# A change to a kernel

A Trainium2 kernel in Tile for eight cores. Each change is traced through the code before it is run; then its result is given, and at the end why.

## The inputs

From the reference program:

~~~python
kernel_name = 'mk_prb_d1_jaxref_r4_ad87c6'
~~~

The reference program's inputs, by name, type and shape, before any split over the cores:

~~~text
L0_attn_x: bfloat16 [2, 2048, 256]
L0_attn_slope_rate: bfloat16 [8, 1, 1]
L0_attn_qkvu_w: bfloat16 [1024, 256]
L0_attn_qkvu_b: bfloat16 [1024]
L0_attn_out_w: bfloat16 [256, 256]
L0_attn_out_b: bfloat16 [256]
L0_attn_theta: bfloat16 [8, 1, 32]
L0_ffn_w_router: bfloat16 [256, 8]
L0_ffn_w1: bfloat16 [8, 256, 1024]
L0_ffn_b1: bfloat16 [8, 1024]
L0_ffn_w2: bfloat16 [8, 1024, 256]
L0_ffn_b2: bfloat16 [8, 256]
~~~

## The kernel

This version passes the check below.

~~~python
import contextlib
import numpy as np
import ml_dtypes
from concourse import bass, mybir
from concourse.libnrt import CoreAddress, get_dma_mask_from_physical, logical_to_physical_core_id
ACT = mybir.ActivationFunctionType
ALU = mybir.AluOpType
AX = mybir.AxisListType
F32 = mybir.dt.float32
BF16 = mybir.dt.bfloat16
F16 = mybir.dt.float16
I32 = mybir.dt.int32
GROUPS = [list(range(8))]
TWO_PI = 6.283185
HALF_PI = 1.5707963
MAGIC = 12582912.0
CAP = 96
CP = CAP + 2
NP = 512 + CAP
def input_shard_spec():
    return {"L0_attn_x": ("core_a", ("core_b", "hbm"), None)}
def _consts():
    p = np.arange(128)
    cb = np.concatenate(
        [
            np.eye(128),
            p[:, None] < p[None, :],
            np.ones((128, 128)),
            p[None, :] >= p[:, None],
            (p[:, None] // 32) == (p[None, :] // 32),
        ],
        axis=1,
    ).astype(ml_dtypes.bfloat16)
    cs = np.zeros((128, 88), np.float32)
    cs[:, 0:8] = np.arange(8)[None, :] - 8
    cs[:, 8:12] = p[:, None] + 128 * np.arange(4)[None, :]
    cs[:, 12:16] = (p[:, None] // 32) == np.arange(4)[None, :]
    e = np.arange(8)
    cs[:, 16:80] = (e[None, :] < e[:, None]).astype(np.float32).reshape(1, 64)
    cs[:, 80:88] = np.arange(8)[None, :]
    cf = np.zeros((8, 128, 17), np.float32)
    for c in range(8):
        cf[c, :, 0] = (c % 4) * 512
        for r in range(8):
            cf[c, :, 1 + r] = (r // 4) == (c // 4)
            cf[c, :, 9 + r] = (r // 4) == (c // 4) and r < c
    return cb, cs, cf.reshape(8 * 128, 17)
def kernel(tc, ins, outs):
    nc = tc.nc
    x = ins["L0_attn_x"]
    out = outs[0]
    cb_np, cs_np, cf_np = _consts()
    cb_d = nc.inline_tensor(cb_np, name="const_bf16")
    cs_d = nc.inline_tensor(cs_np, name="const_f32")
    cf_d = nc.inline_tensor(cf_np, name="const_core")
    with (
        tc.sbuf_pool(name="cst", bufs=1) as cst,
        tc.sbuf_pool(name="wrk", bufs=3) as wrk,
        tc.psum_pool(name="ps", bufs=7) as ps,
        tc.psum_pool(name="acc", bufs=1) as accp,
    ):
        def bank(dtype=F32, cols=512, name="bank"):
            return ps.tile([128, cols], dtype, name=name, tag="bank")
        with tc.manual_schedule(
            engines={mybir.EngineType.PE, mybir.EngineType.Activation, mybir.EngineType.DVE, mybir.EngineType.Pool}
        ):
            posi = cst.tile([128, 512], F32, name="posi")
            nc.gpsimd.iota(posi[:], [[1, 512]], base=0, channel_multiplier=0, allow_small_or_imprecise_dtypes=True)
            warm = cst.tile([128, 512], BF16, name="warm")
            nc.vector.memset(warm[:], 0.0)
            epsb = cst.tile([128, 1], F32, name="epsb")
            nc.vector.memset(epsb[:], 1e-5)
            eps6 = cst.tile([128, 1], F32, name="eps6")
            nc.vector.memset(eps6[:], 1e-6)
            hpi = cst.tile([128, 1], F32, name="hpi")
            nc.vector.memset(hpi[:], HALF_PI)
            x_sb = cst.tile([128, 4, 256], BF16, name="x_sb")
            nc.sync.dma_start(out=x_sb[:], in_=x[0].rearrange("(i p) c -> p i c", p=128))
            pida = nc.scalar.partition_id()
            cf = cst.tile([128, 17], F32, name="cf")
            nc.scalar.dma_start(out=cf[:], in_=cf_d[bass.ds(pida * 128, 128), :])
            theta = cst.tile([128, 2], BF16, name="theta")
            with nc.allow_non_contiguous_dma(reason="256 theta values, one per partition"):
                nc.sync.dma_start(
                    out=theta[:],
                    in_=ins["L0_attn_theta"].rearrange("h o d -> (h o d)").rearrange("(r c) -> c r", c=128),
                )
            cb = cst.tile([128, 640], BF16, name="cb")
            nc.sync.dma_start(out=cb[:], in_=cb_d[:, :])
            wq = cst.tile([128, 8, 256], BF16, name="wq")
            wq_src = ins["L0_attn_qkvu_w"].rearrange("(j p) c -> p j c", p=128)
            nc.sync.dma_start(out=wq[:, 2:6], in_=wq_src[:, 2:6])
            wr = cst.tile([128, 2, 8], BF16, name="wr")
            nc.sync.dma_start(out=wr[:], in_=ins["L0_ffn_w_router"].rearrange("(k p) e -> p k e", p=128))
            dummy = cst.tile([128, 1], F32, name="dummy")
            nc.scalar.activation(dummy[:], epsb[:], ACT.Sqrt)
            nc.sync.dma_start(out=wq[:, 0:2], in_=wq_src[:, 0:2])
            slope = cst.tile([128, 8], BF16, name="slope")
            nc.sync.dma_start(
                out=slope[:], in_=ins["L0_attn_slope_rate"].rearrange("h a b -> (a b) h").to_broadcast([128, 8])
            )
            cs_ = cst.tile([128, 88], F32, name="cs_")
            nc.sync.dma_start(out=cs_[:], in_=cs_d[:, :])
            nc.sync.dma_start(out=wq[:, 6:8], in_=wq_src[:, 6:8])
            rows = cst.tile([88, 128], BF16, name="rows")
            nc.gpsimd.dma_start(out=rows[64:72, :], in_=ins["L0_attn_qkvu_b"].rearrange("(r c) -> r c", c=128))
            nc.gpsimd.dma_start(out=rows[0:64, :], in_=ins["L0_ffn_b1"].rearrange("e (f c) -> (e f) c", c=128))
            nc.gpsimd.dma_start(out=rows[72:88, :], in_=ins["L0_ffn_b2"].rearrange("e (f c) -> (e f) c", c=128))
            queued = []
            def stream(out, in_):
                dma = nc.sync.dma_start(out=out, in_=in_)
                if len(queued) >= 3:
                    tc.add_manual_dep(
                        dma.ins,
                        queued[-3].ins.name,
                        mybir.DependencyInfo(mybir.DependencyClass.Sync, mybir.DependencyReason.DATA),
                        reason="short DMA queue",
                    )
                queued.append(dma)
            w1 = []
            w2 = []
            wo = cst.tile([128, 2, 256], BF16, name="wo")
            bv = cst.tile([128, 256], BF16, name="bv")
            bo = cst.tile([128, 256], BF16, name="bo")
            for e in range(8):
                a = cst.tile([128, 2, 1024], BF16, name=f"w1_{e}")
                stream(out=a[:], in_=ins["L0_ffn_w1"][e].rearrange("(k p) f -> p k f", p=128))
                if e == 0:
                    nc.sync.dma_start(
                        out=bv[:], in_=ins["L0_attn_qkvu_b"][512:768].unsqueeze(0).to_broadcast([128, 256])
                    )
                b = cst.tile([128, 8, 256], BF16, name=f"w2_{e}")
                stream(out=b[:], in_=ins["L0_ffn_w2"][e].rearrange("(k p) c -> p k c", p=128))
                w1.append(a)
                w2.append(b)
                if e == 1:
                    stream(out=wo[:], in_=ins["L0_attn_out_w"].rearrange("(j p) c -> p j c", p=128))
                    nc.sync.dma_start(out=bo[:], in_=ins["L0_attn_out_b"][:].unsqueeze(0).to_broadcast([128, 256]))
            ident = cb[:, 0:128]
            strictu = cb[:, 128:256]
            ones = cb[:, 256:384]
            tri = cb[:, 384:512]
            bd = cb[:, 512:640]
            iota16 = cst.tile([128, 512], F16, name="iota16")
            nc.gpsimd.iota(iota16[:], [[1, 512]], base=0, channel_multiplier=0, allow_small_or_imprecise_dtypes=True)
            ebase = cst.tile([128, 8], F32, name="ebase")
            nc.gpsimd.memset(ebase[:], float(np.float32(np.e)))
            S = accp.tile([128, 4, 128], F32, name="S")
            def warmup(n):
                for _ in range(n):
                    nc.tensor.matmul(
                        S[:].rearrange("p q c -> p (q c)"), warm[:, 0:128], warm[:], start=True, stop=True
                    )
            warmup(6)
            nc.scalar.activation(posi[:], posi[:], ACT.Identity, bias=cf[:, 0:1])
            thp = cst.tile([128, 2], F32, name="thp")
            nc.gpsimd.tensor_scalar(thp[:], theta[:], float(1.0 / (2 * np.pi)), None, ALU.mult)
            us = []
            ts = []
            for a in range(2):
                u = cst.tile([128, 512], F32, name=f"ang_u{a}")
                nc.gpsimd.tensor_scalar(u[:], posi[:], thp[:, a : a + 1], 0.0, ALU.mult, ALU.add)
                us.append(u)
                t = cst.tile([128, 512], F32, name=f"ang_t{a}")
                nc.gpsimd.tensor_scalar(t[:], posi[:], thp[:, a : a + 1], MAGIC, ALU.mult, ALU.add)
                ts.append(t)
            XG = cst.tile([128, 2, NP], BF16, name="XG")
            nc.gpsimd.memset(XG[:, :, 512:NP], 0.0)
            em1 = cst.tile([128, 8], F32, name="em1")
            nc.gpsimd.tensor_tensor(em1[:], ebase[:], slope[:], ALU.pow)
            nc.gpsimd.tensor_scalar(em1[:], em1[:], -1.0, None, ALU.add)
            em1x = cst.tile([128, 2, 4], F32, name="em1x")
            nc.gpsimd.tensor_tensor(
                em1x[:],
                em1[:].rearrange("p (a j) -> p a j", a=2),
                cs_[:, 12:16].unsqueeze(1).to_broadcast([128, 2, 4]),
                ALU.mult,
            )
            maskE = cst.tile([128, 4, 2, 128], BF16, name="maskE")
            def head_mask(h):
                nc.gpsimd.tensor_scalar(maskE[:, h % 4, h // 4, :], tri, em1[:, h : h + 1], None, ALU.mult)
            for h in (0, 4, 1, 5, 2, 6):
                head_mask(h)
            YT = cst.tile([128, 2, NP], BF16, name="YT")
            base = cst.tile([128, 4, 128], BF16, name="base")
            id16 = cst.tile([128, 128], F16, name="id16")
            Sall = cst.tile([128, 8, 128], BF16, name="Sall")
            state_exchange = contextlib.ExitStack()
            cc = state_exchange.enter_context(
                tc.collective(replica_groups=GROUPS, shared_outs=[Sall[:]], sems=1)
            )
            st = cst.tile([128, 4, 6], F32, name="st")
            mv = cst.tile([128, 4, 2], F32, name="mv")
            for i in range(4):
                nc.vector.bn_stats(st[:, i, :], x_sb[:, i, :])
            for i in range(4):
                nc.vector.bn_aggr(mv[:, i, :], st[:, i, :])
            xT = cst.tile([128, 2, 512], BF16, name="xT")
            xTb = []
            for k in range(2):
                b = bank(BF16, 512)
                for i in range(4):
                    nc.tensor.transpose(b[:, i * 128 : (i + 1) * 128], x_sb[:, i, k * 128 : (k + 1) * 128], ident)
                xTb.append(b)
            nc.scalar.copy(xT[:, 0, :], xTb[0][:])
            nc.vector.tensor_copy(xT[:, 1, :], xTb[1][:])
            wT = cst.tile([128, 2, 1024], BF16, name="wT")
            def weight_group(g, eng=None):
                b = bank(BF16, 512)
                for q in range(4):
                    j, k = 2 * g + q % 2, q // 2
                    nc.tensor.transpose(b[:, q * 128 : (q + 1) * 128], wq[:, j, k * 128 : (k + 1) * 128], ident)
                if eng is None:
                    return b
                eng(wT[:, :, g * 256 : (g + 1) * 256], b[:].rearrange("p (k o) -> p k o", k=2))
            warmup(1)
            wg1 = weight_group(1)
            rstd = cst.tile([128, 4], F32, name="rstd")
            nc.scalar.activation(rstd[:], mv[:, :, 1], ACT.Sqrt, bias=epsb[:])
            nc.scalar.activation(dummy[:], epsb[:], ACT.Silu)
            nc.vector.reciprocal(rstd[:], rstd[:])
            lg = bank(F32, 512, name="lg")
            for i in range(4):
                for k in range(2):
                    nc.tensor.matmul(
                        lg[:, i * 8 : (i + 1) * 8], xT[:, k, i * 128 : (i + 1) * 128], wr[:, k, :], start=k == 0, stop=k == 1
                    )
            for k in range(2):
                nc.tensor.matmul(lg[:, 32:40], ones, wr[:, k, :], start=k == 0, stop=k == 1)
            pt = bank(BF16, 128)
            nc.tensor.transpose(pt[:, 0:88], rows[:], ident[0:88, 0:88])
            cols = cst.tile([128, 88], F32, name="cols")
            nc.scalar.copy(cols[:], pt[:, 0:88])
            nc.scalar.copy(wT[:, :, 256:512], wg1[:].rearrange("p (k o) -> p k o", k=2))
            xn = cst.tile([128, 4, 256], BF16, name="xn")
            lgs = cst.tile([128, 8], F32, name="lgs")
            L = cst.tile([128, 4, 8], F32, name="L")
            mx = cst.tile([128, 4], F32, name="mx")
            d = cst.tile([128, 4, 8], F32, name="d")
            eq = cst.tile([128, 4, 8], F32, name="eq")
            sel = cst.tile([128, 4], F32, name="sel")
            mask = cst.tile([128, 4, 8], BF16, name="mask")
            below = cst.tile([128, 4, 8], BF16, name="below")
            eidb = cs_[:, 0:8].unsqueeze(1).to_broadcast([128, 4, 8])
            def normed(i):
                nc.vector.tensor_scalar(
                    xn[:, i, :], x_sb[:, i, :], mv[:, i, 0:1], rstd[:, i : i + 1], ALU.subtract, ALU.mult
                )
            normed(0)
            nc.vector.tensor_copy(lgs[:], lg[:, 32:40])
            normed(1)
            nc.vector.tensor_tensor(
                L[:], lgs[:].unsqueeze(1).to_broadcast([128, 4, 8]), mv[:, :, 0:1].to_broadcast([128, 4, 8]), ALU.mult
            )
            normed(2)
            nc.vector.tensor_tensor(L[:], lg[:, 0:32].rearrange("p (i e) -> p i e", e=8), L[:], ALU.subtract)
            normed(3)
            nc.vector.tensor_reduce(mx[:], L[:], AX.X, ALU.max)
            nc.vector.tensor_tensor(d[:], L[:], mx[:].unsqueeze(2).to_broadcast([128, 4, 8]), ALU.subtract)
            nc.vector.scalar_tensor_tensor(eq[:], d[:], 0.0, eidb, ALU.is_ge, ALU.mult)
            warmup(3)
            xnT = cst.tile([128, 2, 512], BF16, name="xnT")
            xb = [bank(BF16, 512) for k in range(2)]
            for i in range(4):
                for k in range(2):
                    nc.tensor.transpose(xb[k][:, i * 128 : (i + 1) * 128], xn[:, i, k * 128 : (k + 1) * 128], ident)
            nc.vector.tensor_reduce(sel[:], eq[:], AX.X, ALU.min)
            nc.vector.tensor_copy(xnT[:, 0, :], xb[0][:])
            nc.vector.tensor_tensor(mask[:], eidb, sel[:].unsqueeze(2).to_broadcast([128, 4, 8]), ALU.is_equal)
            nc.vector.tensor_tensor(below[:], eidb, sel[:].unsqueeze(2).to_broadcast([128, 4, 8]), ALU.is_gt)
            nc.scalar.copy(xnT[:, 1, :], xb[1][:])
            qT = cst.tile([128, 2, 512], BF16, name="qT")
            kT = cst.tile([128, 2, 512], BF16, name="kT")
            uT = cst.tile([128, 2, 512], BF16, name="uT")
            KR = cst.tile([128, 2, 2, 512], BF16, name="KR")
            QR = cst.tile([128, 2, 2, 512], BF16, name="QR")
            sn = cst.tile([128, 2, 512], BF16, name="sn")
            cs = cst.tile([128, 2, 512], BF16, name="cs")
            V = cst.tile([128, 4, 256], BF16, name="V")
            def project(dst, j, a, func):
                b = bank()
                for k in range(2):
                    nc.tensor.matmul(
                        b[:], wT[:, k, (j + a) * 128 : (j + a + 1) * 128], xnT[:, k, :], start=k == 0, stop=k == 1
                    )
                nc.scalar.activation(dst[:, a, :], b[:], func, bias=cols[:, 64 + j + a : 65 + j + a])
            def reduced(a):
                t = ts[a]
                f = ts[a]
                nc.vector.scalar_tensor_tensor(f[:], t[:], MAGIC, us[a][:], ALU.subtract, ALU.subtract)
                return f
            def sincos(a, f):
                g = us[a]
                if a:
                    nc.vector.tensor_scalar(
                        g[:].bitcast(I32), f[:].bitcast(I32), 0x7FFFFFFF, None, ALU.bitwise_and
                    )
                nc.scalar.activation(sn[:, a, :], f[:], ACT.Sin, scale=TWO_PI)
                if not a:
                    nc.scalar.activation(g[:], f[:], ACT.Abs)
                nc.scalar.activation(cs[:, a, :], g[:], ACT.Sin, bias=hpi[:], scale=-TWO_PI)
            def vbank(i2):
                b = bank()
                for i in range(2):
                    for k in range(2):
                        nc.tensor.matmul(
                            b[:, i * 256 : (i + 1) * 256],
                            xnT[:, k, (2 * i2 + i) * 128 : (2 * i2 + i + 1) * 128],
                            wT[:, k, 512:768],
                            start=k == 0,
                            stop=k == 1,
                        )
                return b
            def vout(i2, b):
                nc.vector.tensor_tensor(
                    V[:, 2 * i2 : 2 * i2 + 2, :],
                    b[:].rearrange("p (i c) -> p i c", i=2),
                    bv[:].unsqueeze(1).to_broadcast([128, 2, 256]),
                    ALU.add,
                )
            def rotate(dst, src, a, s, eng=None):
                (eng or nc.vector).tensor_tensor(dst[:, a, s, :], src[:, a, :], (sn if s else cs)[:, a, :], ALU.mult)
            warmup(1)
            project(kT, 2, 0, ACT.Silu)
            rk = bank(F32, 512, name="rk")
            for jj in range(4):
                nc.tensor.matmul(rk[:, 32:40], ones, below[:, jj, :], start=jj == 0, stop=jj == 3)
            for jj in range(4):
                nc.tensor.matmul(
                    rk[:, 0:32],
                    ones,
                    below[:, jj, :].unsqueeze(1).to_broadcast([128, 4, 8]),
                    start=jj == 0,
                    stop=False,
                    skip_group_check=True,
                )
            for i in range(4):
                for jj in range(i + 1):
                    nc.tensor.matmul(
                        rk[:, i * 8 : (i + 1) * 8],
                        strictu if jj == i else ones,
                        mask[:, jj, :],
                        start=False,
                        stop=jj == i,
                        skip_group_check=True,
                    )
            project(kT, 2, 1, ACT.Silu)
            weight_group(0, nc.scalar.copy)
            f0 = reduced(0)
            rm = cst.tile([128, 4, 8], F32, name="rm")
            nc.vector.tensor_tensor(rm[:], rk[:, 0:32].rearrange("p (i e) -> p i e", e=8), mask[:], ALU.mult)
            slot = cst.tile([128, 4], F32, name="slot")
            nc.vector.tensor_reduce(slot[:], rm[:], AX.X, ALU.add)
            offi = cst.tile([128, 8], I32, name="offi")
            nc.vector.tensor_copy(offi[:], rk[:, 32:40])
            G = cst.tile([128, 4, 512], BF16, name="G")
            for i in range(4):
                nc.vector.tensor_scalar(G[:, i, :], iota16[:], slot[:, i : i + 1], None, ALU.is_equal)
            weight_group(2, nc.scalar.copy)
            sincos(0, f0)
            f1 = reduced(1)
            xgb = [bank(name=f"xg{k}") for k in range(2)]
            for i in range(4):
                for k in range(2):
                    nc.tensor.matmul(
                        xgb[k][:], xn[:, i, k * 128 : (k + 1) * 128], G[:, i, :], start=i == 0, stop=i == 3
                    )
            nc.vector.tensor_copy(XG[:, 0, 0:512], xgb[0][:])
            nc.scalar.copy(XG[:, 1, 0:512], xgb[1][:])
            v0 = vbank(0)
            project(qT, 0, 0, ACT.Silu)
            project(qT, 0, 1, ACT.Silu)
            sincos(1, f1)
            v1 = vbank(1)
            em1p = cst.tile([128, 2], F32, name="em1p")
            nc.vector.tensor_reduce(em1p[:], em1x[:], AX.X, ALU.add)
            for s in (1, 0):
                rotate(KR, kT, 0, s)
            vout(0, v0)
            slot16 = cst.tile([128, 4], F16, name="slot16")
            nc.vector.tensor_copy(slot16[:], slot[:])
            negb = cst.tile([128, 64], F32, name="negb")
            nc.vector.tensor_scalar(negb[:], cols[:, 0:64], -1.0, None, ALU.mult)
            hTb = []
            for r in range(3):
                t = cst.tile([128, 8, CP], BF16, name=f"hT{r}")
                nc.vector.memset(t[:, :, CAP : CAP + 1], 0.0)
                hTb.append(t)
            XE = []
            offr = {}
            def window_at(e):
                offr[e] = nc.values_load(
                    offi[0:1, e : e + 1],
                    engines=[mybir.EngineType.Pool],
                    min_val=0,
                    max_val=512,
                    skip_runtime_bounds_check_because="a prefix sum of the counts of 512 tokens",
                )
            def window(e):
                t = cst.tile([128, 2, CAP], BF16, name=f"XE{e}")
                nc.gpsimd.tensor_copy(t[:], XG[:, :, bass.ds(offr[e], CAP)])
                XE.append(t)
            def layer1(e):
                hT = hTb[e % 3]
                for g in range(2):
                    hb = bank(cols=4 * CAP)
                    for f in range(4):
                        ft = g * 4 + f
                        for k in range(2):
                            nc.tensor.matmul(
                                hb[:, f * CAP : (f + 1) * CAP],
                                w1[e][:, k, ft * 128 : (ft + 1) * 128],
                                XE[e][:, k, :],
                                start=k == 0,
                                stop=k == 1,
                            )
                    if g == 0:
                        for f in range(4):
                            nc.scalar.activation(
                                hT[:, f, 0:CAP],
                                hb[:, f * CAP : (f + 1) * CAP],
                                ACT.Relu,
                                bias=cols[:, e * 8 + f : e * 8 + f + 1],
                            )
                    else:
                        nc.vector.tensor_copy(hT[:, 4:8, CAP], cols[:, e * 8 + 4 : e * 8 + 8])
                        nc.vector.tensor_tensor(
                            hT[:, 4:8, 0:CAP],
                            hb[:].rearrange("p (f n) -> p f n", f=4),
                            negb[:, e * 8 + 4 : e * 8 + 8].unsqueeze(2).to_broadcast([128, 4, CAP]),
                            ALU.max,
                        )
            yes = []
            def layer2(e, on_act=False):
                hT = hTb[e % 3]
                yb = bank(cols=2 * CP, name="yb")
                for c in range(2):
                    for ft in range(8):
                        nc.tensor.matmul(
                            yb[:, c * CP : c * CP + CAP + 1],
                            w2[e][:, ft, c * 128 : (c + 1) * 128],
                            hT[:, ft, 0 : CAP + 1],
                            start=ft == 0,
                            stop=ft == 7,
                        )
                yv = yb[:].rearrange("p (c n) -> p c n", c=2)
                yc = wrk.tile([128, 2], F32, name="yc", bufs=2)
                nc.vector.tensor_tensor(yc[:], yv[:, :, CAP], cols[:, 72 + 2 * e : 74 + 2 * e], ALU.add)
                last = e == 7
                if last:
                    place = nc.values_load(
                        offi[0:1, e : e + 1],
                        engines=[mybir.EngineType.DVE],
                        min_val=0,
                        max_val=512,
                        skip_runtime_bounds_check_because="a prefix sum of the counts of 512 tokens",
                    )
                    dst = YT[:, :, bass.ds(place, CAP)]
                else:
                    ye = cst.tile([128, 2, CAP], BF16, name=f"ye{e}")
                    dst = ye[:]
                    yes.append(ye)
                if on_act:
                    for c in range(2):
                        nc.scalar.activation(dst[:, c, :], yv[:, c, 0:CAP], ACT.Identity, bias=yc[:, c : c + 1])
                else:
                    nc.vector.tensor_tensor(
                        dst, yv[:, :, 0:CAP], yc[:].unsqueeze(2).to_broadcast([128, 2, CAP]), ALU.add
                    )
            def place_rows(e):
                nc.gpsimd.tensor_copy(YT[:, :, bass.ds(offr[e], CAP)], yes[e][:])
            for e in range(4):
                window_at(e)
            for e in range(3):
                window(e)
            bdm = cst.tile([128, 2, 128], BF16, name="bdm")
            for a in range(2):
                nc.gpsimd.tensor_scalar(bdm[:, a, :], bd, em1p[:, a : a + 1], None, ALU.mult)
            window(3)
            for e in range(4, 8):
                window_at(e)
                window(e)
            for h in (3, 7):
                head_mask(h)
            for s in (1, 0):
                rotate(QR, qT, 1, s, nc.gpsimd)
            nc.gpsimd.memset(base[:], 0.0)
            nc.gpsimd.tensor_copy(id16[:], ident)
            kt = cst.tile([128, 4, 4, 128], BF16, name="kt")
            def ktrans(i, eng):
                b = bank(BF16, 512)
                for q in range(4):
                    nc.tensor.transpose(b[:, q * 128 : (q + 1) * 128], KR[:, q // 2, q % 2, i * 128 : (i + 1) * 128], ident)
                eng(kt[:, i].rearrange("p q c -> p (q c)"), b[:])
            Ac = cst.tile([128, 3, 4, 128], BF16, name="Ac")
            def state_step(i):
                for q in range(4):
                    nc.tensor.matmul(
                        S[:, q, :],
                        kt[:, i, q, :],
                        V[:, i, (q // 2) * 128 : (q // 2) * 128 + 128],
                        start=i == 0 and q == 0,
                        stop=True,
                        skip_group_check=True,
                    )
                if i < 3:
                    nc.vector.tensor_tensor(
                        Ac[:, i].rearrange("p (a s) c -> p a s c", a=2),
                        S[:].rearrange("p (a s) c -> p a s c", a=2),
                        bdm[:].unsqueeze(2).to_broadcast([128, 2, 2, 128]),
                        ALU.mult,
                    )
            layer1(0)
            for s in (1, 0):
                rotate(KR, kT, 1, s)
            vout(1, v1)
            layer1(1)
            ktrans(0, nc.scalar.copy)
            ktrans(1, nc.scalar.copy)
            layer2(0)
            ktrans(2, nc.scalar.copy)
            ktrans(3, nc.scalar.copy)
            state_step(0)
            layer1(2)
            state_step(1)
            layer2(1, True)
            state_step(2)
            layer1(3)
            state_step(3)
            Sm = cst.tile([128, 4, 32], BF16, name="Sm")
            for j in range(4):
                nc.vector.tensor_copy(
                    Sm[32 * j : 32 * j + 32], S[32 * j : 32 * j + 32, :, 32 * j : 32 * j + 32]
                )
            for s in (1, 0):
                rotate(QR, qT, 0, s)
            (recv,) = cc.sems
            inc = cc.remote_dma_broadcast_einops(
                Sall[:], Sm[:].rearrange("p q c -> p (q c)"), remote_sem=recv, repeat="R p f -> S p R f"
            )
            nc.gpsimd.tensor_tensor(d[:], d[:], rstd[:].unsqueeze(2).to_broadcast([128, 4, 8]), ALU.mult)
            xo = cst.tile([128, 4, 256], F32, name="xo")
            for i in range(4):
                nc.gpsimd.tensor_tensor(xo[:, i, :], x_sb[:, i, :], bo[:], ALU.add)
            Em = cst.tile([128, 4, 4, 2, 128], BF16, name="Em")
            def energies(c2):
                eb = [bank(name=f"eb{j}") for j in range(4)]
                for c in range(2):
                    for a in range(2):
                        for s in range(2):
                            for j in range(4):
                                i = 2 * c2 + c
                                sl = slice(i * 128, (i + 1) * 128)
                                pp = slice(32 * j, 32 * j + 32)
                                o = (c * 2 + a) * 128
                                nc.tensor.matmul(
                                    eb[j][:, o : o + 128], KR[pp, a, s, sl], QR[pp, a, s, sl], start=s == 0, stop=s == 1
                                )
                for j in range(4):
                    nc.vector.tensor_tensor(
                        Em[:, j, 2 * c2 : 2 * c2 + 2],
                        eb[j][:].rearrange("p (c a n) -> p c a n", c=2, a=2),
                        maskE[:, j].unsqueeze(1).to_broadcast([128, 2, 2, 128]),
                        ALU.mult,
                    )
            sr = bank(F32, 512, name="sr")
            for i in range(4):
                nc.tensor.matmul(
                    sr[:, i * 128 : (i + 1) * 128],
                    slot16[:, i : i + 1].to_broadcast([128, 128]),
                    id16[:],
                    start=True,
                    stop=True,
                )
            srow = cst.tile([128, 512], F16, name="srow")
            nc.scalar.copy(srow[:], sr[:])
            weight_group(3, nc.scalar.copy)
            layer2(2, True)
            energies(0)
            th = cst.tile([128, 4, 8], F32, name="th")
            woT = cst.tile([128, 2, 256], BF16, name="woT")
            b = bank(BF16, 512)
            for q in range(4):
                j, k = q % 2, q // 2
                nc.tensor.transpose(b[:, q * 128 : (q + 1) * 128], wo[:, j, k * 128 : (k + 1) * 128], ident)
            nc.scalar.copy(woT[:], b[:].rearrange("p (k o) -> p k o", k=2))
            layer1(4)
            project(uT, 6, 0, ACT.Identity)
            project(uT, 6, 1, ACT.Identity)
            layer2(3, True)
            nc.scalar.activation(th[:], d[:], ACT.Tanh, scale=0.5)
            energies(1)
            cc.wait_inc(recv, inc, acquire=[Sall[:]])
            state_exchange.close()
            mine = [cst.tile([128, 256], BF16, name=f"mine{i}") for i in range(4)]
            every = [cst.tile([128, 8, 256], BF16, name=f"every{i}") for i in range(4)]
            out_exchange = contextlib.ExitStack()
            cc = out_exchange.enter_context(
                tc.collective(replica_groups=GROUPS, shared_outs=[t[:] for t in every], sems=4)
            )
            coef = cst.tile([128, 8, 2], F32, name="coef")
            nc.gpsimd.tensor_tensor(
                coef[:],
                cf[:, 9:17].unsqueeze(2).to_broadcast([128, 8, 2]),
                em1p[:].unsqueeze(1).to_broadcast([128, 8, 2]),
                ALU.mult,
            )
            nc.gpsimd.tensor_tensor(coef[:], coef[:], cf[:, 1:9].unsqueeze(2).to_broadcast([128, 8, 2]), ALU.add)
            prod = cst.tile([128, 8, 4, 32], F32, name="prod")
            nc.gpsimd.tensor_tensor(
                prod[:].rearrange("p r (a s) c -> p (r a) (s c)", a=2),
                Sall[:].rearrange("p r (a f) -> p (r a) f", a=2),
                coef[:].rearrange("p r a -> p (r a)").unsqueeze(2).to_broadcast([128, 16, 64]),
                ALU.mult,
            )
            layer1(5)
            bs = cst.tile([128, 128], F32, name="bs")
            nc.vector.tensor_reduce(bs[:], prod[:].rearrange("p r q c -> p (q c) r"), AX.X, ALU.add)
            for j in range(4):
                nc.gpsimd.tensor_copy(
                    base[32 * j : 32 * j + 32, :, 32 * j : 32 * j + 32],
                    bs[32 * j : 32 * j + 32].rearrange("p (q c) -> p q c", q=4),
                )
            layer2(4, True)
            for e in range(5):
                place_rows(e)
            GT = cst.tile([128, 4, 512], BF16, name="GT")
            for s in range(4):
                nc.vector.tensor_scalar(GT[:, s, :], srow[:], cs_[:, 8 + s : 9 + s], None, ALU.is_equal)
            for i in range(3):
                nc.vector.tensor_tensor(Ac[:, i], Ac[:, i], base[:], ALU.add)
            yT = cst.tile([128, 4, 2, 128], BF16, name="yT")
            sq = cst.tile([128, 4, 2, 128], BF16, name="sq")
            ra = cst.tile([128, 4], F32, name="ra")
            t1 = cst.tile([128, 4, 256], F32, name="t1")
            def attention(i):
                sl = slice(i * 128, (i + 1) * 128)
                ob = bank(cols=256, name="ob")
                before = Ac[:, i - 1] if i else base
                for a in range(2):
                    oa = ob[:, a * 128 : (a + 1) * 128]
                    for j in range(4):
                        nc.tensor.matmul(
                            ob[32 * j : 32 * j + 32, a * 128 : (a + 1) * 128],
                            V[:, i, a * 128 + 32 * j : a * 128 + 32 * j + 32],
                            Em[:, j, i, a, :],
                            start=a == 0,
                            stop=True,
                            skip_group_check=True,
                        )
                    for s in range(2):
                        nc.tensor.matmul(
                            oa, before[:, a * 2 + s, :], QR[:, a, s, sl], start=False, stop=True, skip_group_check=True
                        )
                ov = ob[:].rearrange("p (a n) -> p a n", a=2)
                nc.scalar.activation(sq[:, i], ov, ACT.Square)
                nc.vector.tensor_tensor(yT[:, i], ov, uT[:, :, sl], ALU.mult)
            def project_out(i):
                pb = bank(name="pb")
                for a in range(2):
                    nc.tensor.matmul(pb[:, 256:257], sq[:, i, a, :], ones[:, 0:1], start=a == 0, stop=a == 1)
                for a in range(2):
                    nc.tensor.matmul(pb[:, 0:256], yT[:, i, a, :], woT[:, a, :], start=a == 0, stop=a == 1)
                return pb
            def residual(i, pb):
                nc.scalar.activation(ra[:, i : i + 1], pb[:, 256:257], ACT.Sqrt, bias=eps6[:], scale=1.0 / 256)
                nc.vector.reciprocal(ra[:, i : i + 1], ra[:, i : i + 1])
                nc.vector.scalar_tensor_tensor(
                    t1[:, i, :], pb[:, 0:256], ra[:, i : i + 1], xo[:, i, :], ALU.mult, ALU.add
                )
            layer1(6)
            layer2(5, True)
            place_rows(5)
            nc.scalar.activation(dummy[:], epsb[:], ACT.Sqrt)
            layer1(7)
            attention(0)
            attention(1)
            layer2(6, True)
            place_rows(6)
            den = cst.tile([128, 4, 8], F32, name="den")
            nc.vector.tensor_scalar(den[:], th[:], -1.0, 1.0, ALU.mult, ALU.add)
            nc.vector.reciprocal(den[:], den[:])
            nc.vector.scalar_tensor_tensor(th[:], th[:], 1.0, den[:], ALU.add, ALU.mult)
            gate = cst.tile([128, 4], F32, name="gate")
            nc.vector.tensor_reduce(gate[:], th[:], AX.X, ALU.add)
            nc.vector.reciprocal(gate[:], gate[:])
            pb0 = project_out(0)
            layer2(7)
            residual(0, pb0)
            pb1 = project_out(1)
            attention(2)
            Y = cst.tile([128, 4, 256], BF16, name="Y")
            for s in range(4):
                b = bank(BF16, 256)
                for c in range(2):
                    nc.tensor.transpose(b[:, c * 128 : (c + 1) * 128], YT[:, c, s * 128 : (s + 1) * 128], ident)
                (nc.scalar.copy if s % 2 else nc.vector.tensor_copy)(Y[:, s, :], b[:])
            def finish(i):
                mo = bank(name="mo")
                for s in range(4):
                    nc.tensor.matmul(
                        mo[:, 0:256], GT[:, s, i * 128 : (i + 1) * 128], Y[:, s, :], start=s == 0, stop=s == 3
                    )
                nc.vector.scalar_tensor_tensor(
                    mine[i][:], mo[:, 0:256], gate[:, i : i + 1], t1[:, i, :], ALU.mult, ALU.add
                )
            finish(0)
            residual(1, pb1)
            attention(3)
            finish(1)
            pb2 = project_out(2)
            residual(2, pb2)
            finish(2)
            pb3 = project_out(3)
            residual(3, pb3)
            finish(3)
            with out_exchange:
                for arm in tc.SwitchCoreId([mybir.EngineType.Pool], n=256):
                    rank = arm.logical % 8
                    node4 = arm.node_id_4
                    me = logical_to_physical_core_id(arm.logical, node4)
                    others = [logical_to_physical_core_id(arm.logical - rank + r, node4) for r in range(8)]
                    masks = [get_dma_mask_from_physical(p, others[0]) for p in others]
                    if rank == 0:
                        cc.wait_entry_barrier(synchronizes=[t[:] for t in every])
                        for i in range(4):
                            cc.wait_inc(
                                cc.sems[i], sum(bin(m).count("1") for m in masks[1:]), acquire=[every[i][:]]
                            )
                    else:
                        to = CoreAddress.from_physical(others[0])
                        for i in range(4):
                            cc.remote_dma(
                                every[i][:, rank, :],
                                mine[i][:],
                                remote_sem=cc.sems[i],
                                pid=to.pnc,
                                routing_id=to.rid,
                                dma_engine_mask=masks[rank],
                            )
            pid = nc.sync.partition_id()
            ov = out.rearrange("b n c -> (b n) c").rearrange("(r i p) c -> p i r c", r=8, i=4)
            with tc.If(pid == 0):
                for i in range(4):
                    nc.sync.dma_start(out=ov[:, i, 0], in_=mine[i][:])
                    if i:
                        nc.sync.dma_start(out=ov[:, i - 1, 1:8], in_=every[i - 1][:, 1:8, :])
                nc.sync.dma_start(out=ov[:, 3, 1:8], in_=every[3][:, 1:8, :])
~~~

## The check

Each version is built for the chip and then run in the instruction-level simulator with its race detector on. The run must end, and the outputs must be finite and agree with the reference within bounds. A version can fail by a data race, a semaphore race, a deadlock, NaN or inf, wrong values, a read of memory that it has not written, or a refusal by the build. The simulator fills memory that was never written with NaN and refuses most reads of bytes that still belong to an earlier tile. Tile gives a tile its slot at its first write; tiles of one tag take their slots in the order in which the code first writes them, while other ready work may be reordered; a deadlock over slots is found when the kernel is built. The race detector takes semaphore waits and drains, with what follows from them, as order. Queue order serves between TensorE's matmuls and transposes, except in the row-tile case below; on another engine it does not order a compute instruction's write after an earlier compute instruction's read, whatever the distance. It also counts as data races, when nothing orders them, two engines on one PSUM bank and 32-partition quadrant, reads included; two matmuls from different row tiles of one tiling mode into one bank and quadrant; and two Pool instructions in which different Q7 cores both read or both write the same 16 partitions, the cores being counted from each operand's start partition. A wait on an engine's compute instruction covers its earlier compute instructions. Most reads of SBUF or PSUM bytes last written under another tensor's name are refused, padding included.

## Change 1, to the kernel above

~~~diff
--- before.py
+++ after.py
@@ -179,7 +179,7 @@
             maskE = cst.tile([128, 4, 2, 128], BF16, name="maskE")
             def head_mask(h):
                 nc.gpsimd.tensor_scalar(maskE[:, h % 4, h // 4, :], tri, em1[:, h : h + 1], None, ALU.mult)
-            for h in (0, 4, 1, 5, 2, 6):
+            for h in (0, 4, 1):
                 head_mask(h)
             YT = cst.tile([128, 2, NP], BF16, name="YT")
             base = cst.tile([128, 4, 128], BF16, name="base")
@@ -265,9 +265,9 @@
                 for k in range(2):
                     nc.tensor.transpose(xb[k][:, i * 128 : (i + 1) * 128], xn[:, i, k * 128 : (k + 1) * 128], ident)
             nc.vector.tensor_reduce(sel[:], eq[:], AX.X, ALU.min)
-            nc.vector.tensor_copy(xnT[:, 0, :], xb[0][:])
             nc.vector.tensor_tensor(mask[:], eidb, sel[:].unsqueeze(2).to_broadcast([128, 4, 8]), ALU.is_equal)
             nc.vector.tensor_tensor(below[:], eidb, sel[:].unsqueeze(2).to_broadcast([128, 4, 8]), ALU.is_gt)
+            nc.vector.tensor_copy(xnT[:, 0, :], xb[0][:])
             nc.scalar.copy(xnT[:, 1, :], xb[1][:])
             qT = cst.tile([128, 2, 512], BF16, name="qT")
             kT = cst.tile([128, 2, 512], BF16, name="kT")
@@ -289,16 +289,10 @@
                 f = ts[a]
                 nc.vector.scalar_tensor_tensor(f[:], t[:], MAGIC, us[a][:], ALU.subtract, ALU.subtract)
                 return f
-            def sincos(a, f):
-                g = us[a]
-                if a:
-                    nc.vector.tensor_scalar(
-                        g[:].bitcast(I32), f[:].bitcast(I32), 0x7FFFFFFF, None, ALU.bitwise_and
-                    )
-                nc.scalar.activation(sn[:, a, :], f[:], ACT.Sin, scale=TWO_PI)
-                if not a:
-                    nc.scalar.activation(g[:], f[:], ACT.Abs)
-                nc.scalar.activation(cs[:, a, :], g[:], ACT.Sin, bias=hpi[:], scale=-TWO_PI)
+            def magnitude(a, f):
+                nc.vector.tensor_scalar(us[a][:].bitcast(I32), f[:].bitcast(I32), 0x7FFFFFFF, None, ALU.bitwise_and)
+            def cosine(a):
+                nc.scalar.activation(cs[:, a, :], us[a][:], ACT.Sin, bias=hpi[:], scale=-TWO_PI)
             def vbank(i2):
                 b = bank()
                 for i in range(2):
@@ -320,8 +314,6 @@
                 )
             def rotate(dst, src, a, s, eng=None):
                 (eng or nc.vector).tensor_tensor(dst[:, a, s, :], src[:, a, :], (sn if s else cs)[:, a, :], ALU.mult)
-            warmup(1)
-            project(kT, 2, 0, ACT.Silu)
             rk = bank(F32, 512, name="rk")
             for jj in range(4):
                 nc.tensor.matmul(rk[:, 32:40], ones, below[:, jj, :], start=jj == 0, stop=jj == 3)
@@ -344,9 +336,10 @@
                         stop=jj == i,
                         skip_group_check=True,
                     )
+            f0 = reduced(0)
+            project(kT, 2, 0, ACT.Silu)
+            nc.scalar.activation(sn[:, 0, :], f0[:], ACT.Sin, scale=TWO_PI)
             project(kT, 2, 1, ACT.Silu)
-            weight_group(0, nc.scalar.copy)
-            f0 = reduced(0)
             rm = cst.tile([128, 4, 8], F32, name="rm")
             nc.vector.tensor_tensor(rm[:], rk[:, 0:32].rearrange("p (i e) -> p i e", e=8), mask[:], ALU.mult)
             slot = cst.tile([128, 4], F32, name="slot")
@@ -357,8 +350,7 @@
             for i in range(4):
                 nc.vector.tensor_scalar(G[:, i, :], iota16[:], slot[:, i : i + 1], None, ALU.is_equal)
             weight_group(2, nc.scalar.copy)
-            sincos(0, f0)
-            f1 = reduced(1)
+            magnitude(0, f0)
             xgb = [bank(name=f"xg{k}") for k in range(2)]
             for i in range(4):
                 for k in range(2):
@@ -367,16 +359,15 @@
                     )
             nc.vector.tensor_copy(XG[:, 0, 0:512], xgb[0][:])
             nc.scalar.copy(XG[:, 1, 0:512], xgb[1][:])
+            f1 = reduced(1)
+            magnitude(1, f1)
             v0 = vbank(0)
-            project(qT, 0, 0, ACT.Silu)
-            project(qT, 0, 1, ACT.Silu)
-            sincos(1, f1)
+            cosine(0)
             v1 = vbank(1)
             em1p = cst.tile([128, 2], F32, name="em1p")
             nc.vector.tensor_reduce(em1p[:], em1x[:], AX.X, ALU.add)
             for s in (1, 0):
                 rotate(KR, kT, 0, s)
-            vout(0, v0)
             slot16 = cst.tile([128, 4], F16, name="slot16")
             nc.vector.tensor_copy(slot16[:], slot[:])
             negb = cst.tile([128, 64], F32, name="negb")
@@ -400,7 +391,7 @@
                 t = cst.tile([128, 2, CAP], BF16, name=f"XE{e}")
                 nc.gpsimd.tensor_copy(t[:], XG[:, :, bass.ds(offr[e], CAP)])
                 XE.append(t)
-            def layer1(e):
+            def layer1(e, all_act=False):
                 hT = hTb[e % 3]
                 for g in range(2):
                     hb = bank(cols=4 * CAP)
@@ -414,13 +405,16 @@
                                 start=k == 0,
                                 stop=k == 1,
                             )
-                    if g == 0:
+                    if g == 0 or all_act:
+                        if g:
+                            nc.vector.memset(hT[:, 4:8, CAP : CAP + 1], 0.0)
                         for f in range(4):
+                            ft = g * 4 + f
                             nc.scalar.activation(
-                                hT[:, f, 0:CAP],
+                                hT[:, ft, 0:CAP],
                                 hb[:, f * CAP : (f + 1) * CAP],
                                 ACT.Relu,
-                                bias=cols[:, e * 8 + f : e * 8 + f + 1],
+                                bias=cols[:, e * 8 + ft : e * 8 + ft + 1],
                             )
                     else:
                         nc.vector.tensor_copy(hT[:, 4:8, CAP], cols[:, e * 8 + 4 : e * 8 + 8])
@@ -480,7 +474,7 @@
             for e in range(4, 8):
                 window_at(e)
                 window(e)
-            for h in (3, 7):
+            for h in (5, 2, 6, 3, 7):
                 head_mask(h)
             for s in (1, 0):
                 rotate(QR, qT, 1, s, nc.gpsimd)
@@ -511,10 +505,16 @@
                         ALU.mult,
                     )
             layer1(0)
+            nc.scalar.activation(sn[:, 1, :], f1[:], ACT.Sin, scale=TWO_PI)
+            cosine(1)
+            vout(0, v0)
             for s in (1, 0):
                 rotate(KR, kT, 1, s)
+            layer1(1)
             vout(1, v1)
-            layer1(1)
+            weight_group(0, nc.scalar.copy)
+            project(qT, 0, 0, ACT.Silu)
+            project(qT, 0, 1, ACT.Silu)
             ktrans(0, nc.scalar.copy)
             ktrans(1, nc.scalar.copy)
             layer2(0)
@@ -613,7 +613,8 @@
                 coef[:].rearrange("p r a -> p (r a)").unsqueeze(2).to_broadcast([128, 16, 64]),
                 ALU.mult,
             )
-            layer1(5)
+            layer1(5, True)
+            nc.scalar.activation(dummy[:], epsb[:], ACT.Sqrt)
             bs = cst.tile([128, 128], F32, name="bs")
             nc.vector.tensor_reduce(bs[:], prod[:].rearrange("p r q c -> p (q c) r"), AX.X, ALU.add)
             for j in range(4):
@@ -624,16 +625,13 @@
             layer2(4, True)
             for e in range(5):
                 place_rows(e)
-            GT = cst.tile([128, 4, 512], BF16, name="GT")
-            for s in range(4):
-                nc.vector.tensor_scalar(GT[:, s, :], srow[:], cs_[:, 8 + s : 9 + s], None, ALU.is_equal)
             for i in range(3):
                 nc.vector.tensor_tensor(Ac[:, i], Ac[:, i], base[:], ALU.add)
             yT = cst.tile([128, 4, 2, 128], BF16, name="yT")
             sq = cst.tile([128, 4, 2, 128], BF16, name="sq")
             ra = cst.tile([128, 4], F32, name="ra")
             t1 = cst.tile([128, 4, 256], F32, name="t1")
-            def attention(i):
+            def attention(i, out=True):
                 sl = slice(i * 128, (i + 1) * 128)
                 ob = bank(cols=256, name="ob")
                 before = Ac[:, i - 1] if i else base
@@ -652,6 +650,11 @@
                         nc.tensor.matmul(
                             oa, before[:, a * 2 + s, :], QR[:, a, s, sl], start=False, stop=True, skip_group_check=True
                         )
+                if out:
+                    weighted(i, ob)
+                return ob
+            def weighted(i, ob):
+                sl = slice(i * 128, (i + 1) * 128)
                 ov = ob[:].rearrange("p (a n) -> p a n", a=2)
                 nc.scalar.activation(sq[:, i], ov, ACT.Square)
                 nc.vector.tensor_tensor(yT[:, i], ov, uT[:, :, sl], ALU.mult)
@@ -671,10 +674,12 @@
             layer1(6)
             layer2(5, True)
             place_rows(5)
-            nc.scalar.activation(dummy[:], epsb[:], ACT.Sqrt)
             layer1(7)
             attention(0)
             attention(1)
+            GT = cst.tile([128, 4, 512], BF16, name="GT")
+            for s in range(4):
+                nc.vector.tensor_scalar(GT[:, s, :], srow[:], cs_[:, 8 + s : 9 + s], None, ALU.is_equal)
             layer2(6, True)
             place_rows(6)
             den = cst.tile([128, 4, 8], F32, name="den")
@@ -687,8 +692,7 @@
             pb0 = project_out(0)
             layer2(7)
             residual(0, pb0)
-            pb1 = project_out(1)
-            attention(2)
+            ob2 = attention(2, False)
             Y = cst.tile([128, 4, 256], BF16, name="Y")
             for s in range(4):
                 b = bank(BF16, 256)
@@ -704,6 +708,8 @@
                 nc.vector.scalar_tensor_tensor(
                     mine[i][:], mo[:, 0:256], gate[:, i : i + 1], t1[:, i, :], ALU.mult, ALU.add
                 )
+            pb1 = project_out(1)
+            weighted(2, ob2)
             finish(0)
             residual(1, pb1)
             attention(3)
~~~

### Trace

1. The diff, hunk by hunk.
 - `head_mask` (Pool): heads 5, 2, 6 move from the early loop to the later one. Touches `maskE`.
 - The `xnT[:, 0, :]` copy moves below `mask` and `below` (DVE). Reads `xb[0]`.
 - `sincos` is split into `magnitude` (DVE, writes `us[a]`) and `cosine` (ACT, writes `cs[:, a, :]`). The `sn` Sin becomes a bare call.
 - A `warmup(1)` goes, and `project(kT, 2, 0, ...)` moves after the `rk` matmuls. `f0`, the Sin into `sn[:, 0, :]` and `kT` half 1 follow. `weight_group(0)` leaves this place.
 - `magnitude(0, f0)`, `f1` and `magnitude(1, f1)` stand around the `xgb` copies. Both `qT` projections, `sincos(1, f1)` and `vout(0, v0)` leave; `cosine(0)` enters.
 - `layer1` gains `all_act`: ACT Relu for ft 4..7 and a memset of column 96 of `hT`.
 - After `layer1(0)`: Sin into `sn[:, 1, :]`, `cosine(1)`, `vout(0, v0)`. After `layer1(1)`: `vout(1, v1)`, `weight_group(0)`, both `qT` projections.
 - `layer1(5, True)`; the Sqrt dummy moves up; `GT` moves down; `attention` is split with `weighted`; `pb1` moves after the Y transposes. Tag "bank", 7 slots.

2. `head_mask`. `maskE` is read by `energies`, much later. All eight heads are written by then: 0, 4, 1 early and 5, 2, 6, 3, 7 in the later loop. The list is complete, and each call reads only `tri` and `em1`.

3. `xnT` copy. Does anything read `xnT[:, 0]` before it? The first reader is `project(kT, 2, 0, ...)`, now later still. `mask` and `below` depend on `sel` and the constant `eidb`, not on `xnT` or `xb[0]`, so the swap is closed.

4. First half of the angles. `f0 = reduced(0)` writes `ts[0]` in place. The Sin reads it into `sn[:, 0]`; `magnitude(0, f0)` writes `us[0]`, whose earlier reader is `reduced(0)` on the same engine; `cosine(0)` then reads `us[0]`. The bitcast and-mask is the form that the earlier code applied for a=1. `rotate(KR, kT, 0, s)` follows `cosine(0)` and reads `kT[:, 0]`, `sn[:, 0]`, `cs[:, 0]`, all written before it.

5. Second half of the angles. `f1` and `us[1]` are written on DVE before `v0`. Their consumers, `nc.scalar.activation(sn[:, 1, :], f1[:], ...)` and `cosine(1)`, come after `layer1(0)`. `rotate(KR, kT, 1, s)` on DVE comes after those, so that reader has its data. The other readers of half 1 of `sn` and `cs` are the `QR` rotations.

6. Readers of `qT`. Two places call `rotate(QR, qT, ...)`. One is `for s in (1, 0): rotate(QR, qT, 0, s)`, after `Sm`, long after the new projections. The other is the context of the second `head_mask` loop: `rotate(QR, qT, 1, s, nc.gpsimd)`. The diff leaves that loop where it was, before `base`'s memset, before `ktrans` is defined and before `layer1(0)`.

7. Question: who writes `qT[:, 1, :]` before that Pool instruction? The original `project(qT, 0, 1, ACT.Silu)` stood beside `v0` and is removed there. The only one left follows `layer1(1)` and `weight_group(0)`. The same holds for `sn[:, 1, :]` and `cs[:, 1, :]`, written only after `layer1(0)`. With s=1 first, the instruction is a Pool multiply of `qT[:, 1, :]` by `sn[:, 1, :]`, both [128, 512] bf16. At that point in the code neither has a writer, and for `qT` no byte of the tile has one, since the half 0 projection moved too.

8. Could a dependency bring the later write forward? Dependencies come from the access history in code order. The read has no earlier write to depend on, and the later ACT writes become writes after a read that wait for Pool. The engines are under `manual_schedule`, and nothing in the printed lines orders ACT's Silu ahead of the Pool multiply. The multiply therefore takes whatever lies in never-written bytes, on every schedule. `sn` and `cs` have a slot through half 0, with half 1 unwritten; `qT` has not yet had a first write to give it one. The Trainium skill does not say how a builder treats such a read. By the check's wording it is a read of memory never written.

9. Banks around the moved projections. Counting from `v0` as 0: `v0` 0, `v1` 1, `layer1(0)` 2 and 3, `layer1(1)` 4 and 5, `weight_group(0)` 6, then `qT` half 0 takes 7 and needs one of the earlier banks freed. `vout(0, v0)` stands before `layer1(1)`'s DVE work and needs only `v0` and `bv`. `qT` half 1, number 8, needs a second of them freed; `v1` is freed by `vout(1, v1)`, which follows DVE work on bank 5, already produced by PE. No cycle.

10. `wT` for q. `weight_group(0, nc.scalar.copy)` writes columns 0:256 immediately before the `qT` projections read them. `kT` uses 256:512, from `wg1`. Ordered.

11. `layer1(5, True)`. `hT` is `hTb[2]`; the memset zeroes column 96 for ft 4..7, and Relu carries the full bias `cols[:, 40+ft]`. The yc correction is then zero plus b2, as relu(h+b) requires. The values agree.

12. Tail. `ob2` is held over four Y banks, and `pb0` is freed by `residual(0, pb0)` before them. Live at most: `ob2`, Y banks, `pb1`, each drained by ACT or DVE instructions that wait only on earlier PE work. `GT` is written before `finish(0)`. The Sqrt dummy only warms a table.

13. Weighing: steps 2 to 5 and 9 to 12 close. Steps 6 to 8 do not: the Pool rotation of half 1 of `QR` precedes every write of `qT` and of half 1 of `sn` and `cs`. It is certain and met well before any output. NaN would be its consequence, but the read itself should be caught first. The forecast is a failure by a read of never-written memory.

Verdict before the run: it reads memory that it has not written, or goes out of bounds (chance of passing: 3 in 100).

### Result

The version read memory that it had not written, or went out of bounds.

~~~text
concourse.bass_interp.WorkerFailure: Worker process crashed during simulation: 1 (exit code 1), 2 (exit code 1), 3 (exit code 1), 4 (exit code 1), 5 (exit code 1), 6 (exit code 1), 7 (exit code 1), 8 (exit code 1)
Worker 1 raised RuntimeError: Attempt to read data for sbuf tensor qT_310 (id: 71) accessed memory that's uninitialized
(The other workers' errors are in this exception's `raised`, and on stderr.)
~~~

## Trying a fix

Steps 6 to 8 found this fault: the message's `qT_310` is the tile that `rotate(QR, qT, 1, s, nc.gpsimd)` reads before its projections. The rotation must follow `project(qT, 0, 1, ACT.Silu)`, which also puts it after the writes of `sn` and `cs` half 1.

~~~diff
--- before.py
+++ after.py
@@ -477,6 +477,4 @@
             for h in (5, 2, 6, 3, 7):
                 head_mask(h)
-            for s in (1, 0):
-                rotate(QR, qT, 1, s, nc.gpsimd)
             nc.gpsimd.memset(base[:], 0.0)
             nc.gpsimd.tensor_copy(id16[:], ident)
@@ -516,4 +514,6 @@
             project(qT, 0, 0, ACT.Silu)
             project(qT, 0, 1, ACT.Silu)
+            for s in (1, 0):
+                rotate(QR, qT, 1, s, nc.gpsimd)
             ktrans(0, nc.scalar.copy)
             ktrans(1, nc.scalar.copy)
~~~

The Pool rotation now depends on written halves of `qT`, `sn` and `cs`, and still precedes `energies` and the Pool work of the exchange. The windows stand ahead of it, so `layer1(0)` and `layer1(1)` do not wait on it and no cycle forms. It takes no bank or new tile. With seven slots the moved projections reuse banks freed earlier; `v0` and `v1` are both drained by earlier DVE work. A fault hidden in the reordered tail is the remaining risk. Chance of passing: 90 in 100.

The patched version passed the check.

The run confirms that no read of unwritten memory remains and that no slot deadlock or race follows; the patched version was not run on a chip. The patch cures the fault with no order beyond what the data needs. It gives up only the rotation's early place on Pool, which the moved projections rule out. The other reader, `rotate(QR, qT, 0, s)`, already stands after them, so no other place needs mending.

## Why change 1 failed

The rule that decides the case is that Tile derives dependencies from the accesses traced so far: a read with no earlier write has nothing to wait for, and a write further down only becomes a write after that read. Before the change, both `qT` projections and `sincos(1, f1)` stood above the Pool rotation.

On a chip (not run) the multiply would take stale SBUF bytes into half 1 of `QR`, which `energies` and `attention` use: wrong results, by the code's own data flow.

The trace in hindsight. Steps 6 to 8 decided it and hold: the moved projections had a Pool reader left in place. One loose order: step 1 can be read as placing `f0` after `project(kT, 2, 0, ...)`, while the change writes `f0 = reduced(0)` just before it; nothing turns on it. Step 12's "wait only on earlier PE work" is too narrow: `weighted(2, ob2)` also reads `uT`, from ACT, and `residual(1, pb1)` reads `xo`, from Pool. Both are written earlier in the code, so no cycle follows. Step 9's count from `v0` holds: 0, 1, 2 and 3, 4 and 5, 6, then 7 and 8. The patched version keeps the lines of steps 9 and 12 and passed, so their finding of no cycle over the banks is borne out.

To carry over. When a producer is moved later in a Tile kernel, search for every reader of the bytes that it writes, those on other engines included, and check that each still stands after the write in code order.
